# A change to a kernel

A Trainium2 kernel in raw Bass. Each change is traced through the code before it is run; then its result is given, and at the end why.

## The inputs

From the reference program:

~~~python
kernel_name = 'mk_perceiver_d2_seqx_r8_4d8f72'
~~~

The reference program's inputs, by name, type and shape:

~~~text
x: float32 [32, 64, 128]
ctx_1024: float32 [32, 128, 128]
mask_Bx1xSxS2_ik1: int32 [32, 1, 64, 128]
L0_xattn_WQ: float32 [128, 1024]
L0_xattn_WK: float32 [128, 1024]
L0_xattn_WV: float32 [128, 1024]
L0_xattn_WO: float32 [1024, 128]
L0_xattn_bO: float32 [128]
L0_attn_scale1: float32 [128]
L0_attn_scale2: float32 [128]
L0_attn_gamma: float32 [128]
L0_attn_qkv_w: float32 [384, 128]
L0_attn_proj_w: float32 [128, 128]
L0_attn_proj_b: float32 [128]
L0_attn_conv1_w: float32 [256, 128]
L0_attn_conv1_b: float32 [256]
L0_attn_conv2_w: float32 [128, 256]
L0_attn_conv2_b: float32 [128]
L0_ffn_router_w: float32 [128, 4]
L0_ffn_router_b: float32 [4]
L0_ffn_wq: float32 [4, 128, 128]
L0_ffn_bq: float32 [4, 128]
L0_ffn_wk: float32 [4, 128, 128]
L0_ffn_bk: float32 [4, 128]
L0_ffn_wv: float32 [4, 128, 128]
L0_ffn_bv: float32 [4, 128]
L0_ffn_wo: float32 [4, 128, 128]
L0_ffn_bo: float32 [4, 128]
L1_xattn_W_out: float32 [128, 128]
L1_xattn_b_out: float32 [128]
L1_attn_Wq: float32 [128, 128]
L1_attn_bq: float32 [128]
L1_attn_Wk: float32 [128, 128]
L1_attn_bk: float32 [128]
L1_attn_Wv: float32 [128, 128]
L1_attn_bv: float32 [128]
L1_attn_Wo: float32 [128, 128]
L1_attn_bo: float32 [128]
L1_attn_rel_emb: float32 [511, 8]
L1_ffn_ln1_weight: float32 [128]
L1_ffn_ln1_bias: float32 [128]
L1_ffn_ln2_weight: float32 [128]
L1_ffn_ln2_bias: float32 [128]
L1_ffn_qkv_weight: float32 [256, 128]
L1_ffn_proj_weight: float32 [128, 128]
L1_ffn_router_weight: float32 [128, 8]
L1_ffn_moe_w1: float32 [8, 128, 512]
L1_ffn_moe_w2: float32 [8, 512, 128]
~~~

## The kernel

This version passes the check below. Parts that the changes do not touch are left out, as marked.

~~~python
from contextlib import ExitStack
import concourse.bass as bass
from concourse import mybir
from concourse.alu_op_type import AluOpType as ALU
ACT = mybir.ActivationFunctionType
AX = mybir.AxisListType
F32 = mybir.dt.float32
BF16 = mybir.dt.bfloat16
I32 = mybir.dt.int32
U32 = mybir.dt.uint32
B, S, D = 32, 64, 128
KEYS = 128
HEADS = 16
HD = D // HEADS
DK = 64
P = 128
TILES = B * S // P
TB = P // S
# ... lines 19 to 23 left out
E1, TOPK, FFN = 8, 2, 512
CAP = 640
DENSE = 2
SLOTS = (E1 - DENSE) * CAP
# ... lines 28 to 51 left out
RCOLS = _at
# ... lines 53 to 59 left out
        self.par = (j // units) % 2
# ... lines 61 to 66 left out
def run_units(eng, units, tiles, step, tail=3, peel=2):
# ... lines 68 to 77 left out
def wait(eng, sem, value):
    if isinstance(value, int):
        if value <= 0:
            return
    else:
        assert value.min_val > 0, "a wait in a loop has to be on a count above zero"
    eng.wait_ge(sem, value)
# ... lines 85 to 91 left out
def bc(ap, shape):
    return ap.broadcast_to(shape)
def build(nc, A, out):
    es = ExitStack()
    with es:
        def sb(name, shape, dt=F32):
            return es.enter_context(nc.sbuf_tensor(name, shape, dt))
# ... lines 99 to 108 left out
        R = sb("R", [P, RCOLS])
        X = sb("X", [P, TILES, D])
# ... lines 111 to 118 left out
        def w(name, lo=0, n=None):
            o, width = OFF[name]
            return W[:, o + lo:o + (lo + n if n is not None else width)]
# ... lines 122 to 128 left out
        psO = es.enter_context(nc.psum_tensor("mixed", [P, 512], F32))
        psM = es.enter_context(nc.psum_tensor("misc", [P, 512], F32))
        def dram(name, shape, dt=F32):
            return nc.dram_tensor(name, shape, dt, kind="Internal").ap()
        shared = dict(nc=nc, A=A, out=out, es=es, early=early, sb=sb, sems=sems, W=W, R=R, X=X, XnT=XnT, ctx=ctx, ctxT=ctxT, nhalf=nhalf, rows5=rows5, rows6=rows6, rows7=rows7, w=w, row=row,
                     ident=ident, ps4=ps4, psS=psS, psT=psT, psO=psO, psM=psM, dram=dram)
        K = type("K", (), shared)
# ... lines 136 to 146 left out
def load(K):
    K.load = K.sems(K.es, "load_", "x weights ctxT ctx rows rest const")
def norm_stats(dve, stats, st6, mv, src, groups, var_ready):
    for t in range(TILES):
        last = dve.bn_stats(st6[:, t, :], src[:, t, :])
# ... lines 152 to 154 left out
        last = dve.bn_aggr(mv[:, t, :], st6[:, t, :])
        if (t + 1) % (TILES // groups) == 0:
            last.then_inc(var_ready, 1)
def group_stats(dve, s, st6, mv, src, g):
    tiles = range(4 * g, 4 * g + 4)
    for t in tiles:
        last = dve.bn_stats(st6[:, t, :], src[:, t, :])
# ... lines 162 to 164 left out
        last = dve.bn_aggr(mv[:, t, :], st6[:, t, :])
# ... lines 166 to 169 left out
        last = dve.tensor_scalar(xn[:, t, :], src[:, t, :], mv[:, t, 0:1], rstd[:, t:t + 1], ALU.subtract, ALU.mult)
    last.then_inc(s["normed"], 1)
def twice_scale(pool, K, s, mv, rstd, g):
    tiles = slice(4 * g, 4 * g + 4)
    pool.wait_ge(s["var"], g + 1)
    pool.tensor_scalar(rstd[:, 0, tiles], mv[:, tiles, 1], 1.0 + LN_EPS, LN_EPS ** 2, ALU.mult, ALU.add).then_inc(s["scaled"], 1)
    pool.wait_ge(s["scaled"], g + 1)
    pool.tensor_tensor(rstd[:, 0, tiles], rstd[:, 0, tiles], K.nhalf[:, tiles], ALU.pow).then_inc(s["rstd"], 1)
def layer_norm(K, tag, router=None, keep=None, src=None, affine=None):
# ... lines 179 to 182 left out
    with ExitStack() as st:
        s = K.sems(st, tag, "stats scaled var vareps rstd normed turned copied logits logitsout xT")
# ... lines 185 to 187 left out
        xT = sb("xT", [P, 2, G * P])
        with nc.Block() as block:
            @block.vector
            def _(dve):
                def logits(g):
                    dve.wait_ge(s["logits"], g + 1)
                    dve.tensor_copy(router[2][:, g * G:(g + 1) * G, :],
                                    K.psO[:, 0:G * router[1]].rearrange("p (g e) -> p g e", g=G)).then_inc(s["logitsout"], 1)
                norm_stats(dve, s["stats"], st6, mv, src, groups, s["var"])
                for g in range(groups):
# ... lines 198 to 201 left out
                    if affine is not None:
                        rows = xn[:, g * G:(g + 1) * G, :]
# ... lines 204 to 213 left out
            def _(pe):
                for g in range(groups):
# ... lines 216 to 220 left out
                    if router is not None:
                        pe.wait_ge(s["xT"], g + 1)
# ... lines 223 to 228 left out
            def _(act):
                for g in range(groups):
                    act.wait_ge(s["turned"], g + 1)
                    if router is not None:
                        wait(act, s["logits"], g - 1)
                        act.copy(xT[:, g % 2, :], K.psS[g % 2][:, 0:G * P]).then_inc(s["xT"], 1)
                    act.copy(K.XnT[:, g * G * P:(g + 1) * G * P], K.psS[g % 2][:, 0:G * P]).then_inc(s["copied"], 1)
            @block.gpsimd
            def _(pool):
                for g in range(groups):
                    tiles = slice(g * G, (g + 1) * G)
                    pool.wait_ge(s["var"], g + 1)
                    pool.tensor_scalar(rstd[:, tiles], mv[:, tiles, 1], LN_EPS, None, ALU.add).then_inc(s["vareps"], 1)
                    pool.wait_ge(s["vareps"], g + 1)
                    pool.tensor_tensor(rstd[:, tiles], rstd[:, tiles], K.nhalf[:, tiles], ALU.pow).then_inc(s["rstd"], 1)
UNIT_SEMS = "scored maxed shifted exped turned tcopied mixed recip normed "
class Attention:
    def __init__(self, K, st, s, tag, total, keys, scale, cols=UCOL):
        self.K, self.s, self.total, self.keys, self.scale, self.cols = K, s, total, keys, scale, cols
        self.groups = cols // keys
        nc = K.nc
        self.P = st.enter_context(nc.sbuf_tensor(tag + "P", [P, 2, cols], F32))
# ... lines 251 to 300 left out
def front(K, AQ, VO):
# ... lines 302 to 304 left out
    with ExitStack() as st:
# ... lines 306 to 309 left out
        products = [(left, right, dst, r, hh) for left, right, dst in (("WQT", "WKT", AQ), ("WVT", "WO", VO))
                    for r in range(2) for hh in range(2)]
        psW = [K.psT[:, 0:512], K.psT[:, 512:1024]]
        with nc.Block() as block:
            @block.sync
            def _(sp):
                sp.dma_start(K.X[:, :, :], K.A["x"].rearrange("t p d -> p t d")).then_inc(ld["x"], 16)
                sp.dma_start(K.W[:, 0:P], K.A["wpack"][:, 0:P]).then_inc(ld["x"], 16)
                sp.dma_start(K.W[:, P:EARLY], K.A["wpack"][:, P:EARLY]).then_inc(ld["weights"], 16)
                sp.dma_start(K.ctxT[:, :, :], K.A["ctxT"].rearrange("b d k -> d b k")).then_inc(ld["ctxT"], 16)
                sp.dma_start(K.ctx[:, :, :], K.A["ctx"].rearrange("b k d -> k b d")).then_inc(ld["ctx"], 16)
# ... lines 321 to 331 left out
            def _(pool):
                pool.memset(K.nhalf[:, :], -0.5).then_inc(ld["const"], 1)
                pool.wait_ge(ld["const"], 1)
                for g in range(groups):
                    tiles = slice(g * G, (g + 1) * G)
                    pool.wait_ge(s["var"], g + 1)
                    pool.tensor_scalar(rstd[:, tiles], mv[:, tiles, 1], LN_EPS, None, ALU.add).then_inc(s["vareps"], 1)
                    pool.wait_ge(s["vareps"], g + 1)
                    pool.tensor_tensor(rstd[:, tiles], rstd[:, tiles], K.nhalf[:, tiles], ALU.pow).then_inc(s["rstd"], 1)
            @block.tensor
            def _(pe):
                def product(i):
                    left, right, _, r, hh = products[i]
                    wait(pe, s["preout"], i - 1)
                    for c in range(4):
                        rows = slice(hh * 64, hh * 64 + 64)
                        last = pe.matmul(psW[i % 2][:, c * P:(c + 1) * P], w(left, (4 * r + c) * P, P)[rows, :],
                                         w(right, (4 * r + c) * P, P)[rows, :], start=True, stop=True)
# ... lines 350 to 365 left out
            def _(act):
# ... lines 367 to 369 left out
                for g in range(groups):
                    turned(g)
                    for i in (2 * g, 2 * g + 1):
                        _, _, dst, r, hh = products[i]
                        act.wait_ge(s["pre"], i + 1)
                        act.copy(dst[:, bass.ds(8 * r + hh, 4, 2), :],
                                 psW[i % 2].rearrange("p (c d) -> p c d", c=4)).then_inc(s["preout"], 1)
# ... lines 377 to 383 stand in the diff
        AQ = sb("AQ", [P, HEADS, D])
        VO = sb("VO", [P, HEADS, D])
        front(K, AQ, VO)
        xs = sb("xs", [P, 2, P])
        GT = sb("GT", [P, 2, TB, HEADS, S])
        cs = sb("cs", [KEYS, 2, D])
        blank = sb("blank", [P, CAP // P, ROW7])
# ... lines 391 to 395 left out
        M = K.psM
        at.reader = "read", 2
        ahead = [K.psM, K.psO]
        with nc.Block() as block:
            @block.sync
            def _(sp):
                sp.dma_start(K.R[:, :], K.A["rpack"].partition_broadcast(P)).then_inc(K.load["rows"], 16)
                sp.dma_start(K.W[:, EARLY:], K.A["wpack"][:, EARLY:]).then_inc(K.load["rest"], 16)
                sp.wait_ge(K.load["rest"], 16)
                sp.wait_ge(s["filled"], 2)
# ... lines 406 to 413 stand in the diff
                def tile_in(a):
                    if not a.inside(TOTAL):
                        return
                    wait(pool, s["gt"], 4 * (a.t - 1))
                    pool.tensor_copy(xs[:, a.par, :], K.XnT[:, bass.ds(a.t * P, P)]).then_inc(s["xin"], 1)
# ... lines 419 to 428 left out
                    pool.tensor_tensor(pr, pr, bc(rl[:, a.up, :].unsqueeze(2), [P, PAIRS, KEYS]), ALU.mult).then_inc(
                        s["scaled"], 1)
                def slots():
                    pool.memset(blank[:, :, :], 0.0).then_inc(s["filled"], 1)
                    pool.wait_ge(s["filled"], 1)
# ... lines 434 to 440 stand in the diff
                        tile_in(a.plus(2 * U))
                    context(a.plus(1))
                    scale(a.plus(1))
                    if a.n == 12:
                        slots()
# ... lines 446 to 453 left out
            def _(pe):
# ... lines 455 to 473 left out
                def read(a, r):
# ... lines 475 to 479 left out
                    if a.u == 1 and r == 0:
                        wait(pe, s["yout"], a.t)
                    pe.matmul(K.psO[:, :], cs[:, a.up, :], at.PT[:, a.up, r * 512:(r + 1) * 512], start=True,
                              stop=True).then_inc(s["read"], 1)
                def outputs(a):
# ... lines 485 to 488 left out
                    for h in range(HEADS):
                        last = pe.matmul(K.psO[:, 0:D], RT[:, a.par, h, :], VO[:, h, :], start=(h == 0), stop=(h == HEADS - 1))
# ... lines 491 to 510 left out
            def _(act):
# ... lines 512 to 520 left out
                def read(a, r):
# ... lines 522 to 525 left out
                    act.copy(RT[:, a.par, 8 * r:8 * r + 8, a.u * S:(a.u + 1) * S],
                             K.psO[:, :].rearrange("p (h q) -> p h q", h=8)).then_inc(s["rtout"], 1)
# ... lines 528 to 541 left out
            def _(dve):
# ... lines 543 to 551 left out
                def finish(a):
# ... lines 553 to 555 left out
                    dve.tensor_tensor(yb[:, a.par, :], K.psO[:, 0:D], K.row("bO"), ALU.add).then_inc(s["yout"], 1)
                    dve.wait_ge(s["yout"], a.t + 1)
# ... lines 558 to 566 left out
                dve.wait_ge(K.load["rows"], 16)
# ... lines 568 to 571 left out
def stage_linear(K):
    nc, w, row = K.nc, K.w, K.row
    G, GROUPS = 2, TILES // 2
    N = G * P
    K.Xmid = K.early.enter_context(nc.sbuf_tensor("Xmid", [P, TILES, D], F32))
    K.downG = K.early.enter_context(nc.sbuf_tensor("downG", [P, 2, D], F32))
    with ExitStack() as st:
# ... lines 579 to 593 left out
        with nc.Block() as block:
# ... lines 595 to 709 left out
            def _(act):
                def xT(a):
# ... lines 712 to 816 left out
def stage_mlp(K):
    nc, w, row = K.nc, K.w, K.row
    G, GROUPS = 2, TILES // 2
    N = G * P
    with ExitStack() as st:
        s = K.sems(st, "m2_", "weights ss scaled rs xn turned xnT h gelu y ya xsum")
# ... lines 823 to 825 left out
        xn, xnT, hT = sb("xn", [P, 2, G, D]), sb("xnT", [D, 2, N]), sb("hT", [P, 2, 2, N])
# ... lines 827 to 829 left out
        with nc.Block() as block:
# ... lines 831 to 890 left out
            def _(act):
                def xT(a):
# ... lines 893 to 897 left out
                def gelu(a):
# ... lines 899 to 901 left out
                    for c in range(2):
                        act.wait_ge(s["h"], 2 * a.n + c + 1)
                        act.activation(hT[:, a.par, c, :], pH[c][:, 0:N], ACT.Gelu, bias=w("conv1_b", c, 1)).then_inc(s["gelu"], 1)
# ... lines 905 to 910 left out
            def _(pe):
# ... lines 912 to 919 left out
                def up(a):
# ... lines 921 to 923 left out
                    for c in range(2):
                        wait(pe, s["gelu"], 2 * (a.n - 1) + c + 1)
                        pe.matmul(pH[c][:, 0:N], W1[:, c * P:(c + 1) * P], xnT[:, a.par, :], start=True,
                                  stop=True).then_inc(s["h"], 1)
                def down(a):
                    if not inside(a):
                        return
                    pe.wait_ge(s["gelu"], 2 * (a.n + 1))
# ... lines 932 to 955 left out
def next_norm(K):
    s = K.sems(K.es, "n5_", "stats var vareps rstd normed turned copied")
    st6, mv, rstd = K.rows5
    K.n5 = s, mv, rstd
# ... lines 960 to 969 left out
    def scale(pool, g):
        tiles = slice(4 * g, 4 * g + 4)
        pool.wait_ge(s["var"], g + 1)
        pool.tensor_scalar(rstd[:, tiles], mv[:, tiles, 1], LN_EPS, None, ALU.add).then_inc(s["vareps"], 1)
        pool.wait_ge(s["vareps"], g + 1)
        pool.tensor_tensor(rstd[:, tiles], rstd[:, tiles], K.nhalf[:, tiles], ALU.pow).then_inc(s["rstd"], 1)
    K.next_stats, K.next_scale = stats, scale
def stage_two_attentions(K):
    nc, w, row = K.nc, K.w, K.row
    K.late = K.sems(K.es, "late_", "context")
    next_norm(K)
    K.mask = K.early.enter_context(nc.sbuf_tensor("mask", [P, TILES, KEYS], I32))
    with ExitStack() as keep:
        rt = lambda n, sh, dt=F32: keep.enter_context(nc.sbuf_tensor("e3_" + n, sh, dt))
# ... lines 984 to 991 left out
        rx, ex, rank = rt("rx", [P, TILES]), rt("ex", [P, TILES, E0]), rt("rank", [P, TILES, E0])
        less, negm = rt("less", [P, TILES, E0, E0]), rt("negm", [P, TILES * E0])
        with ExitStack() as st:
# ... lines 995 to 1002 left out
            Pr, PT = sb("P", [P, 2, UCOL]), sb("PT", [P, 2, UCOL])
# ... lines 1004 to 1007 left out
            M = K.psM
# ... lines 1009 to 1021 left out
            with nc.Block() as block:
                @block.sync
                def _(sp):
                    sp.dma_start(K.mask[:, :, :], K.A["mask"].rearrange("t p k -> p t k")).then_inc(K.late["context"], 16)
                @block.gpsimd
                def _(pool):
# ... lines 1028 to 1051 left out
                    def rows_scale(g):
                        if g >= groups:
                            return
                        tiles = slice(g * G, (g + 1) * G)
                        pool.wait_ge(m["var"], g + 1)
                        pool.tensor_scalar(crs[:, tiles], cmv[:, tiles, 1], LN_EPS, None, ALU.add).then_inc(m["vareps"], 1)
                        pool.wait_ge(m["vareps"], g + 1)
                        pool.tensor_tensor(crs[:, tiles], crs[:, tiles], K.nhalf[:, tiles], ALU.pow).then_inc(m["rstd"], 1)
# ... lines 1060 to 1080 left out
                    for g in range(groups):
                        tiles = slice(g * G, (g + 1) * G)
                        pool.wait_ge(q["var"], g + 1)
                        pool.tensor_scalar(rstd[:, tiles], mv[:, tiles, 1], LN_EPS, None, ALU.add).then_inc(q["vareps"], 1)
                        pool.wait_ge(q["vareps"], g + 1)
                        pool.tensor_tensor(rstd[:, tiles], rstd[:, tiles], K.nhalf[:, tiles], ALU.pow).then_inc(q["rstd"], 1)
# ... lines 1087 to 1116 left out
                def _(pe):
# ... lines 1118 to 1164 left out
                    def score(n):
# ... lines 1166 to 1171 left out
                        tiles = [(r, b, slice(32 * r, 32 * r + 32), slice(64 * b, 64 * b + 64)) for b in range(TB) for r in range(4)]
# ... lines 1173 to 1222 left out
                    def rows_turn(tiles):
                        pe.wait_ge(m["normed"], tiles[-1] + 1)
# ... lines 1225 to 1227 left out
                    def wide_score(n):
# ... lines 1229 to 1239 left out
                        for b in range(TB):
                            for g in range(2):
                                rows = slice(64 * u + 32 * g, 64 * u + 32 * g + 32)
# ... lines 1243 to 1247 left out
                    def wide_out(t):
                        pe.wait_ge(c["oTc"], t + 1)
                        pe.matmul(K.psO[:, 384:384 + D], coT[:, :], w("W_outT"), start=True, stop=True).then_inc(c["wo"], 1)
# ... lines 1251 to 1321 left out
                def _(act):
# ... lines 1323 to 1371 left out
                    act.copy(neg[:, :, :, :], K.psO[:, 0:2 * P].rearrange("p (i b k) -> p i b k", i=2, b=TB)).then_inc(
# ... lines 1373 to 1396 left out
                def _(dve):
# ... lines 1398 to 1424 left out
                    def wide_mask(g):
# ... lines 1426 to 1428 left out
                        tiles = slice(g * G, (g + 1) * G)
                        dve.tensor_scalar(cneg[:, tiles, :], K.mask[:, tiles, :], 0.0, NEG1, ALU.is_equal, ALU.mult).then_inc(
# ... lines 1431 to 1463 left out
                    def wide_finish(t):
                        dve.wait_ge(c["wo"], t + 1)
                        wait(dve, c["xsum"], t - 1)
                        dve.tensor_tensor(ca[:, t % 2, :], K.psO[:, 384:384 + D], row("b_out"), ALU.add).then_inc(c["ysum"], 1)
# ... lines 1468 to 1484 left out
                    def finish(t):
# ... lines 1486 to 1488 left out
                        dve.tensor_tensor(ya[:, :], K.psO[:, 384:384 + D], yb[:, t % 2, :], ALU.add).then_inc(s["ysum"], 1)
# ... lines 1490 to 1564 left out
def stage_relative(K):
# ... lines 1566 to 1568 left out
    K.n6 = n6 = K.sems(K.es, "n6_", "stats var scaled rstd normed cols colsout turned copied")
    K.xn6 = K.es.enter_context(nc.sbuf_tensor("n6_xn", [P, TILES, D], F32))
    dist = K.dram("hbm_dist", (TILES, P, SPAN * HEADS))
    with ExitStack() as st:
# ... lines 1573 to 1576 left out
        GT, GROUPS = 4, TILES // 4
# ... lines 1578 to 1583 left out
        Pr, PT, mx = sb("P", [P, 2, UCOL]), sb("PT", [P, 2, UCOL]), sb("mx", [P, 2, HEADS])
# ... lines 1585 to 1590 left out
        with nc.Block() as block:
            @block.sync
            def _(sp):
                def store(t):
                    for i in range(4):
                        sp.wait_ge(s[f"zo{i}"], t + 1)
                    sp.dma_start(dist[t, :, :], Z[:, t % SLOTS5, :, :, :].rearrange("p i j h -> p (i j h)")).then_inc(
                        s[f"st{t % SLOTS5}"], 16)
                def load(t):
                    sp.wait_ge(s[f"st{t % SLOTS5}"], 16 * (t // SLOTS5 + 1))
                    wait(sp, s["biased"], t - AHEAD + 1)
                    wait(sp, s["added"], t - AHEAD + 1)
# ... lines 1603 to 1614 left out
            def _(pool):
                def constants():
                    blocks = w("blockmask").rearrange("p (a b) -> p a b", b=2)
                    pool.tensor_tensor(mask2[:, :], blocks[:, :, 0], blocks[:, :, 1], ALU.add).then_inc(s["const"], 1)
                    pool.tensor_scalar(rel[:, :], w("relT"), float(HD) ** 0.5, None, ALU.mult).then_inc(s["const"], 1)
# ... lines 1620 to 1645 left out
            def _(pe):
# ... lines 1647 to 1656 left out
                def group(g):
# ... lines 1658 to 1660 left out
                    pe.matmul(K.psO[:, :], w("WqT"), K.XnT[:, cols], start=True, stop=True).then_inc(s["q"], 1)
                    pe.matmul(K.psM[:, :], w("WkT"), K.XnT[:, cols], start=True, stop=True).then_inc(s["k"], 1)
# ... lines 1663 to 1674 left out
                def distances(t):
                    pe.wait_ge(s["qout"], t // GT + 1)
                    for i in range(4):
                        rows = slice(32 * i, 32 * i + 32)
# ... lines 1679 to 1684 left out
                def score(t):
# ... lines 1686 to 1689 left out
                    pe.matmul(K.psS[t % 2][:, 0:512].rearrange("p (i h k) -> p i k h", i=2, h=4), K.ident,
                              S2[:, t % AHEAD, 0:2, :, :], start=True, stop=False,
                              skip_group_check=True).then_inc(s["added"], 1)
                    pe.wait_ge(s["kin"], t + 1)
                    for b in range(TB):
                        for r in range(2):
                            rows = slice(64 * r, 64 * r + 64)
# ... lines 1697 to 1721 left out
                def oturn(t):
# ... lines 1723 to 1726 left out
                    pe.transpose(K.psM[:, 0:P], o[:, t % 2, :], K.ident).then_inc(s["oT"], 1)
                def out(t):
# ... lines 1729 to 1731 left out
                    pe.matmul(K.psM[:, P:P + D], oT[:, :], w("WoT"), start=True, stop=True).then_inc(s["wo"], 1)
# ... lines 1733 to 1756 left out
            def _(act):
# ... lines 1758 to 1764 left out
                def rows_out(g):
# ... lines 1766 to 1768 left out
                    act.copy(K.XnT[:, g * GT * P:(g + 1) * GT * P], K.psM[:, :]).then_inc(m["copied"], 1)
                rows_out(0)
                for g in range(GROUPS):
                    cols = slice(g * GT * P, (g + 1) * GT * P)
                    act.wait_ge(s["q"], g + 1)
                    act.activation(QT[:, cols], K.psO[:, :], ACT.Identity, bias=w("bq1")).then_inc(s["qout"], 1)
                    act.wait_ge(s["k"], g + 1)
                    act.activation(KT[:, cols], K.psM[:, :], ACT.Identity, bias=w("bk1")).then_inc(s["kout"], 1)
# ... lines 1777 to 1795 left out
                def outT(t):
# ... lines 1797 to 1800 left out
                    act.copy(oT[:, :], K.psM[:, 0:P]).then_inc(s["oTc"], 1)
# ... lines 1802 to 1806 left out
            def _(dve):
# ... lines 1808 to 1812 left out
                def values(g):
                    dve.wait_ge(s["v"], 2 * (g + 1))
                    dve.wait_ge(s["const"], 3)
                    dst = Vbd[:, g * GT:(g + 1) * GT, :, :, :, 0:HD].rearrange("p t b c h d -> p (t b c) h d")
# ... lines 1817 to 1865 left out
                def finish(t):
# ... lines 1867 to 1870 left out
                    dve.tensor_tensor(K.X[:, t, :], K.psM[:, P:P + D], K.X[:, t, :], ALU.add).then_inc(s["xsum"], 1)
# ... lines 1872 to 1880 left out
def norm_twice(K):
# ... lines 1882 to 1885 left out
    with ExitStack() as st:
        wb = st.enter_context(nc.sbuf_tensor("n6_wb", [D, 2], F32))
        grouped = K.XnT[:, :].rearrange("d (u b s) -> d u b s", u=TILES, b=4)
        with nc.Block() as block:
# ... lines 1890 to 1900 left out
            def _(pe):
                pe.transpose(K.psM[:, 0:P], K.row("ln1w"), K.ident)
                pe.transpose(K.psM[:, P:2 * P], K.row("ln1b"), K.ident).then_inc(s["cols"], 1)
# ... lines 1904 to 1910 left out
            def _(act):
                act.wait_ge(s["cols"], 1)
                act.copy(wb[:, :], K.psM[:, 0:2 * P].rearrange("p (a b) -> p a b", a=2)[:, :, 0]).then_inc(s["colsout"], 1)
# ... lines 1914 to 1919 left out
def moe_ahead(K):
    nc, es = K.nc, K.es
    K.late = K.sems(es, "moe_", "dense const")
    sb = lambda n, sh: es.enter_context(nc.sbuf_tensor("r7_" + n, sh, F32))
    M = type("M", (), {})
    M.xe, M.ye = K.xe, K.ye
    M.w1, M.w2 = sb("w1", [D, DENSE, FFN]), sb("w2", [P, DENSE, FFN // P, D])
    M.less, M.sparse, M.first = sb("less", [P, TILES, E1, E1]), sb("sparse", [P, E1]), sb("first", [P, E1])
    M.offs, M.spare = sb("offs", [P, TOPK, TILES, E1]), sb("spare", [P, TOPK, TILES])
    K.moe = M
def stage_causal(K):
# ... lines 1931 to 1933 left out
    K.H = K.es.enter_context(nc.sbuf_tensor("H", [P, TILES, D], F32))
    with ExitStack() as st:
# ... lines 1936 to 1940 left out
        K.n7 = n7 = K.sems(K.es, "n7_", "stats var vareps rstd normed cols colsout turned copied logits")
        st7, mv7, rs7 = K.rows7
        NB, G, T2 = NB6, 4, 2
        UNITS, GROUPS, GT = TILES // T2, TILES // 4, 4
# ... lines 1945 to 1948 left out
        Pr, PT, mx = sb("P", [P, 2, UCOL]), sb("PT", [P, 2, UCOL]), sb("mx", [P, 2, 32])
# ... lines 1950 to 1954 left out
        with nc.Block() as block:
            @block.sync
            def _(sp):
                FC = FFN // P
                sp.dma_start(A7.w1[:, :, :], bass.AP(K.A["w1"].tensor, 0, [[FFN, D], [D * FFN, DENSE], [1, FFN]])).then_inc(
                    K.late["dense"], 16)
                sp.dma_start(A7.w2[:, :, :, :], bass.AP(K.A["w2"].tensor, 0, [[FC * D, P], [FFN * D, DENSE], [1, FC * D]])).then_inc(
                    K.late["dense"], 16)
            @block.gpsimd
            def _(pool):
# ... lines 1965 to 1981 left out
                for k in range(TOPK):
                    pool.tensor_scalar(A7.spare[:, k, :], w("token"), float(SLOTS + k * N), None, ALU.add).then_inc(
# ... lines 1984 to 1997 left out
            def _(pe):
# ... lines 1999 to 2013 left out
                def score(n):
# ... lines 2015 to 2021 left out
                    for x in range(T2):
                        for b in range(NB):
                            for r in range(2):
                                rows = slice(64 * r, 64 * r + 64)
# ... lines 2026 to 2061 left out
                def out(g):
                    pe.wait_ge(s["oTc"], UNITS)
                    pe.wait_ge(s["shifted"], UNITS)
# ... lines 2065 to 2085 left out
            def _(act):
# ... lines 2087 to 2095 left out
                def tcopy(n):
                    if not 0 <= n < UNITS:
# ... lines 2098 to 2103 left out
                def exp(n):
                    if n >= UNITS:
                        return
                    act.wait_ge(s["shifted"], n + 1)
                    for half in range(2):
                        cols = slice(half * 512, (half + 1) * 512)
                        act.activation(Pr[:, n % 2, cols], Pr[:, n % 2, cols], ACT.Exp, scale=SCALE).then_inc(s["exped"], 1)
                def outT(n):
                    if not 0 <= n < UNITS:
                        return
                    act.wait_ge(s["oT"], n + 1)
                    act.copy(oT[:, T2 * n:T2 * (n + 1), :, :],
                             K.psM[:, 0:T2 * P].rearrange("p (u b s) -> p u b s", u=T2, b=NB)).then_inc(s["oTc"], 1)
                for n in range(UNITS + 2):
# ... lines 2118 to 2121 left out
            def _(dve):
# ... lines 2123 to 2126 left out
                for g in range(GROUPS):
                    dve.wait_ge(s["v"], g + 1)
                    dst = Vbd[:, g * GT:(g + 1) * GT, :, :, :, 0:HD].rearrange("p t b g j d -> p (t b g) j d")
                    dve.tensor_tensor(dst, bc(psV[g % 2].rearrange("p (x d) -> p x d", d=HD).unsqueeze(2), [P, 64, 4, HD]),
                                      bc(w("blockmask").unsqueeze(1).unsqueeze(3), [P, 64, 4, HD]), ALU.mult).then_inc(
                                          s["vout"], 1)
                def shift(n):
                    if n >= UNITS:
# ... lines 2135 to 2144 left out
                def normalise(n):
                    if not 0 <= n < UNITS:
# ... lines 2147 to 2149 left out
                    ps = K.psO[:, 0:288].rearrange("p (h e) -> p h e", e=HD + 1)
# ... lines 2151 to 2155 left out
                def finish(g):
                    tiles = slice(g * GT, (g + 1) * GT)
                    dve.wait_ge(s["wo"], g + 1)
                    dve.wait_ge(s["H"], 1)
                    dve.tensor_tensor(K.H[:, tiles, :],
                                      K.psS[g // 2][:, (g % 2) * 512:(g % 2 + 1) * 512].rearrange("p (t d) -> p t d", t=GT),
                                      K.H[:, tiles, :], ALU.add).then_inc(s["H"], 1)
                for n in range(UNITS + 2):
# ... lines 2164 to 2169 left out
def norm_route(K, xn, logits, affine):
# ... lines 2171 to 2173 left out
    with ExitStack() as st:
        s = K.n7
        _, mv, rstd = K.rows7
        with nc.Block() as block:
            @block.vector
            def _(dve):
# ... lines 2180 to 2183 left out
                dve.tensor_copy(logits[:, :, :], K.psO[:, 0:TILES * E1].rearrange("p (t e) -> p t e", t=TILES))
            @block.tensor
            def _(pe):
# ... lines 2187 to 2192 left out
                def route(g):
                    pe.wait_ge(s["copied"], g + 1)
                    for t in range(g * G, (g + 1) * G):
                        last = pe.matmul(K.psO[:, t * E1:(t + 1) * E1], K.XnT[:, t * P:(t + 1) * P], w("rw5"), start=True,
                                         stop=True)
                    return last
                pe.transpose(K.psM[:, 0:P], row("ln2w"), K.ident)
                pe.transpose(K.psM[:, P:2 * P], row("ln2b"), K.ident).then_inc(s["cols"], 1)
# ... lines 2201 to 2206 left out
            def _(act):
                act.wait_ge(s["cols"], 1)
                act.copy(affine[:, :], K.psM[:, 0:2 * P].rearrange("p (a b) -> p a b", a=2)[:, :, 0]).then_inc(s["colsout"], 1)
# ... lines 2210 to 2214 left out
def stage_moe(K):
    nc, w, row = K.nc, K.w, K.row
    M = K.moe
    xe, ye, sparse, offs, spare, less = M.xe, M.ye, M.sparse, M.offs, M.spare, M.less
    R, FC = CAP // P, FFN // P
    NS = E1 - DENSE
    with ExitStack() as keep:
        rt = lambda n, sh, dt=F32: keep.enter_context(nc.sbuf_tensor("f7_" + n, sh, dt))
        logits, rows = rt("logits", [P, TILES, E1]), rt("rows", [P, TILES, ROW7])
        affine = rt("affine", [D, 2])
# ... lines 2225 to 2231 stand in the diff
            slot, picked = sb("slot", [P, TOPK, TILES, E1]), sb("picked", [P, TOPK, TILES])
            into, gate = sb("into", [P, TOPK, TILES], U32), sb("gate", [P, TILES, DENSE])
            dT = sb("dT", [P, 4, FC, 512])
            xin, xT = sb("xin", [P, 2, R, ROW7]), sb("xT", [D, 2, CAP])
# ... lines 2236 to 2245 stand in the diff
            with nc.Block() as block:
                @block.sync
                def _(sp):
                    def weights(i):
                        if i >= NS:
                            return
                        e, par = DENSE + i, i % 2
# ... lines 2253 to 2259 stand in the diff
                        if i >= NS:
                            return
                        par = i % 2
                        wait(sp, s["xT"], i - 1)
                        sp.dma_start(xin[:, par, :, :], bass.AP(xe.tensor, i * (CAP * ROW7),
                                                                [[ROW7, P], [P * ROW7, R], [1, ROW7]])).then_inc(
                                                                    s[f"xin{par}"], 16)
                    weights(0)
                    weights(1)
                    sp.wait_ge(s["scattered"], 16 * TILES * TOPK)
                    rows_in(0)
                    rows_in(1)
                    for i in range(NS):
# ... lines 2273 to 2289 stand in the diff
                def _(dve):
                    ch = Chain(s["chain"])
                    ch.link(dve, dve.tensor_reduce(mx[:, :], logits[:, :, :], AX.X, ALU.max))
                    dve.tensor_tensor(ex[:, :, :], logits[:, :, :], bc(mx[:, :].unsqueeze(2), TE), ALU.subtract).then_inc(
                        s["shifted"], 1)
                    for e in range(E1):
                        le = logits[:, :, e:e + 1]
                        if e + 1 < E1:
                            last = dve.tensor_tensor(less[:, :, e + 1:, e], logits[:, :, e + 1:], bc(le, [P, TILES, E1 - e - 1]),
                                                     ALU.is_le)
                        if e:
                            last = dve.tensor_tensor(less[:, :, 0:e, e], logits[:, :, 0:e], bc(le, [P, TILES, e]), ALU.is_lt)
                    ch.link(dve, last)
                    ch.link(dve, dve.tensor_reduce(rank[:, :, :], less[:, :, :, :], AX.X, ALU.add))
                    dve.tensor_scalar(sel[:, :, :], rank[:, :, :], float(TOPK), None, ALU.is_lt).then_inc(s["counted"], 1)
# ... lines 2305 to 2312 stand in the diff
                    ch.link(dve, dve.tensor_reduce(mx[:, :], ex[:, :, :], AX.X, ALU.add))
                    ch.link(dve, dve.reciprocal(mx[:, :], mx[:, :]))
                    ch.link(dve, dve.tensor_tensor(ex[:, :, :], ex[:, :, :], bc(mx[:, :].unsqueeze(2), TE), ALU.mult))
                    dve.wait_ge(s["summed"], 1)
                    many = bc(pos.unsqueeze(1), KTE)
                    ch.link(dve, dve.tensor_tensor(slot[:, :, :, :], many, offs[:, :, :, :], ALU.add))
                    dve.scalar_tensor_tensor(gate[:, :, :], pos[:, :, 0:DENSE], float(CAP), ex[:, :, 0:DENSE], ALU.is_lt, ALU.mult)
                    dve.scalar_tensor_tensor(rows[:, :, D:D + NS], pos[:, :, DENSE:], float(CAP), ex[:, :, DENSE:], ALU.is_lt,
                                             ALU.mult)
                    ch.link(dve, dve.scalar_tensor_tensor(slot[:, :, :, :], many, float(CAP), slot[:, :, :, :], ALU.is_lt,
# ... lines 2323 to 2327 left out
                    def weigh_dense(u):
                        e, g = divmod(u, 4)
                        dve.wait_ge(s["dy"], u + 1)
                        if e == 0:
                            dve.wait_ge(s["placed"], 1)
                        wait(dve, s["dyout"], u - 3)
# ... lines 2334 to 2337 left out
                        last.then_inc(s["dyout"], 1)
                    def rows_in(i):
                        if i >= NS:
# ... lines 2341 to 2343 left out
                        dve.tensor_copy(ids[:, i, :], xin[:, par, :, D + NS + i])
                        dve.tensor_copy(wt[:, i, :], xin[:, par, :, D + i])
                        wait(dve, s["h"], FC * (i - 1))
                        dve.tensor_scalar(xT[:, par, :], K.psS[0][:, 0:CAP], affine[:, 0:1], affine[:, 1:2], ALU.mult,
                                          ALU.add).then_inc(s["xT"], 1)
                    for u in range(UNITS - 1):
                        weigh_dense(u)
                    rows_in(0)
                    weigh_dense(UNITS - 1)
# ... lines 2353 to 2374 stand in the diff
                    for t in range(TILES):
                        for k in range(TOPK):
# ... lines 2377 to 2384 stand in the diff
                def _(act):
                    act.wait_ge(s["shifted"], 1)
                    act.activation(ex[:, :, :], ex[:, :, :], ACT.Exp).then_inc(s["exped"], 1)
                    for u in range(UNITS):
                        wait(act, s["dy"], u - 3)
                        for f in range(FC):
                            act.wait_ge(s["dh"], FC * u + f + 1)
# ... lines 2392 to 2398 stand in the diff
                @block.tensor
                def _(pe):
                    def dense_up(u):
                        if u >= UNITS:
                            return
# ... lines 2404 to 2408 left out
                    def dense_down(u):
                        e, g = divmod(u, 4)
                        pe.wait_ge(s["dgelu"], FC * (u + 1))
                        wait(pe, s["dyout"], u - 1)
                        for i in range(4):
                            for f in range(FC):
                                last = pe.matmul(down_bank(u)[:, i * D:(i + 1) * D], dT[:, u % 4, f, i * P:(i + 1) * P],
                                                 M.w2[:, e, f, :], start=(f == 0), stop=(f == FC - 1))
                        last.then_inc(s["dy"], 1)
                    def positions():
                        pe.wait_ge(s["counted"], 1)
                        last = pe.matmul(pos, w("tri"), sel[:, :, :], start=True, stop=False, skip_group_check=True)
                        for t in range(TILES - 1):
                            n = TILES - 1 - t
                            last = pe.matmul(pos[:, t + 1:, :], w("ones"), bc(sel[:, t:t + 1, :], [P, n, E1]), start=False,
# ... lines 2424 to 2430 left out
                    def turn(i):
                        if i >= NS:
                            return
                        pe.wait_ge(s[f"xin{i % 2}"], 16 * (i // 2 + 1))
                        wait(pe, s["xT"], i)
                        for r in range(R):
                            last = pe.transpose(K.psS[0][:, r * P:(r + 1) * P], xin[:, i % 2, r, 0:D], K.ident)
                        last.then_inc(s["turned"], 1)
                    for u in range(UNITS):
                        if u == UNITS - 1:
                            pe.wait_ge(s["dgelu"], FC * UNITS)
# ... lines 2442 to 2444 left out
                    for i in range(NS):
                        par = i % 2
                        pe.wait_ge(s["xT"], i + 1)
                        pe.wait_ge(s[f"w1in{par}"], 16 * (i // 2 + 1))
                        for f in range(FC):
                            wait(pe, s["gelu"], FC * i + f - 1)
                            if (i, f) == (0, 1):
                                pe.wait_ge(s["dyout"], UNITS)
                            for lo, n in ((0, 512), (512, CAP - 512)):
                                last = pe.matmul(psH[f % 2][:, lo:lo + n], w1[:, par, f * P:(f + 1) * P],
                                                 xT[:, par, lo:lo + n], start=True, stop=True)
                            last.then_inc(s["h"], 1)
                        turn(i + 1)
                        pe.wait_ge(s["gelu"], FC * (i + 1))
# ... lines 2459 to 2471 stand in the diff
    from concourse.bass_utils import run_bass_kernel_spmd as run
    I = {k: np.asarray(v) for k, v in inputs.items()}
    f = np.float32
    def chunked(a, n):
        return a.reshape(n, P, -1).transpose(1, 0, 2).reshape(P, -1)
# ... lines 2477 to 2480 left out
    pack = {
# ... lines 2482 to 2491 left out
        "token": (p[:, None] + P * np.arange(16)[None, :]).astype(f),
# ... lines 2493 to 2506 left out
    rows = {"bO": "L0_xattn_bO", "gamma": "L0_attn_gamma", "proj_b": "L0_attn_proj_b", "conv2_b": "L0_attn_conv2_b",
# ... lines 2508 to 2510 left out
    arrays = {
# ... lines 2512 to 2514 left out
        "w1": I["L1_ffn_moe_w1"], "w2": I["L1_ffn_moe_w2"].reshape(E1, FFN // P, P, D).transpose(0, 2, 1, 3),
        "wpack": np.concatenate([pack[n] for n, _ in PACK], 1),
        "rpack": np.concatenate([I[rows[n]].reshape(-1) for n, _ in ROWS]),
# ... lines 2518 to 2526 left out
~~~

## The check

Each version is built for the chip and then run in the instruction-level simulator with its race detector on. The run must end, and the outputs must be finite and agree with the reference within bounds. A version can fail by a data race, a semaphore race, a deadlock, NaN or inf, wrong values, a read of memory that it has not written, or a refusal by the build. The simulator fills memory that was never written with NaN and refuses most reads of bytes that still belong to an earlier tile.

## Change 1, to the kernel above

~~~diff
--- before.py
+++ after.py
@@ -377,7 +377,7 @@
 def stage_cross_wide(K):
     nc, w = K.nc, K.w
     K.xe = K.dram("hbm_slots", (SLOTS + TOPK * TILES * P, ROW7))
-    K.ye = K.dram("hbm_results", (TOPK * TILES * P + SLOTS, D))
+    K.ye = K.dram("hbm_results", ((TOPK + 1) * TILES * P + SLOTS, D))
     with ExitStack() as st:
         s = K.sems(st, "c1_", UNIT_SEMS + "filled preset chain cin gt gtout read rtout scaled y yout xin")
         sb = lambda n, sh, dt=F32: st.enter_context(nc.sbuf_tensor("c1_" + n, sh, dt))
@@ -406,8 +406,8 @@
                 for i in range(E1 - DENSE):
                     sp.dma_start(K.xe[i * CAP:(i + 1) * CAP, :].rearrange("(r p) d -> p r d", p=P), blank[:, :, :]).then_inc(
                         s["preset"], 16)
-                sp.dma_start(K.ye[0:TOPK * TILES * P, :].rearrange("(r p) d -> p r d", p=P),
-                             bc(blank[:, 0:1, 0:D], [P, TOPK * TILES, D])).then_inc(s["preset"], 16)
+                sp.dma_start(K.ye[0:(TOPK + 1) * TILES * P, :].rearrange("(r p) d -> p r d", p=P),
+                             bc(blank[:, 0:1, 0:D], [P, (TOPK + 1) * TILES, D])).then_inc(s["preset"], 16)
                 sp.wait_ge(s["preset"], 16 * (E1 - DENSE + 1))
             @block.gpsimd
             def _(pool):
@@ -434,7 +434,7 @@
                     pool.wait_ge(K.load["rest"], 16)
                     for i in range(E1 - DENSE):
                         last = pool.tensor_scalar(blank[:, :, D + E1 - DENSE + i], w("token")[:, 0:CAP // P],
-                                                  float(TOPK * TILES * P + i * CAP), None, ALU.add)
+                                                  float((TOPK + 1) * TILES * P + i * CAP), None, ALU.add)
                     last.then_inc(s["filled"], 1)
                 def step(a):
                     if a.u == 0:
@@ -2225,7 +2225,7 @@
         norm_route(K, rows[:, :, 0:D], logits, affine)
         with ExitStack() as st:
             s = K.sems(st, "e7_", "chain shifted exped counted summed placed scattered dh dgelu dy dyout xin0 xin1 w1in0 "
-                                  "w1in1 w2in0 w2in1 turned xT h gelu y yout back0 back1 back2 back3 loaded0 loaded1 loaded2 loaded3 added stored")
+                                  "w1in1 w2in0 w2in1 turned xT h gelu y yout back0 back1 back2 back3 loaded0 loaded1 loaded2 loaded3 last0 last1 last2 last3 added stored")
             sb = lambda n, sh, dt=F32: st.enter_context(nc.sbuf_tensor("e7_" + n, sh, dt))
             mx, ex, rank = sb("mx", [P, TILES]), sb("ex", [P, TILES, E1]), sb("rank", [P, TILES, E1])
             sel, pick = sb("sel", [P, TILES, E1]), sb("pick", [P, TOPK, TILES, E1])
@@ -2236,10 +2236,11 @@
             w1, w2 = sb("w1", [D, 2, FFN]), sb("w2", [P, 2, FC, D])
             hT, yo = sb("hT", [P, 2, FC, CAP]), sb("yo", [P, 2, R, D])
             ids, wt = sb("ids", [P, NS, R], U32), sb("wt", [P, NS, R])
-            Y = dT[:, 0:TOPK, :, :].rearrange("p k f n -> p k (f n)").rearrange("p k (t d) -> p k t d", d=D)
+            Y = dT[:, 0:TOPK + 1, :, :].rearrange("p k f n -> p k (f n)").rearrange("p k (t d) -> p k t d", d=D)
             psH = [K.psS[1], K.psT]
             up_bank = lambda f: K.psS[f // 2][:, (f % 2) * 512:(f % 2 + 1) * 512]
             down_bank = lambda u: K.psT[:, (u % 2) * 512:(u % 2 + 1) * 512]
+            result_bank = lambda n: (K.psM if n % 2 else K.psO)[:, (n // 2 % 4) * D:(n // 2 % 4 + 1) * D]
             UNITS = DENSE * 4
             TE, KTE = [P, TILES, E1], [P, TOPK, TILES, E1]
             pos = K.psO[:, 0:P].rearrange("p (t e) -> p t e", t=TILES)
@@ -2253,7 +2254,7 @@
                         wait(sp, s["h"], FC * (i - 1))
                         sp.dma_start(w1[:, par, :], bass.AP(K.A["w1"].tensor, e * (D * FFN), [[FFN, D], [1, FFN]])).then_inc(
                             s[f"w1in{par}"], 16)
-                        wait(sp, s["y"], i - 1)
+                        wait(sp, s["y"], R * (i - 1))
                         sp.dma_start(w2[:, par, :, :], bass.AP(K.A["w2"].tensor, e * (FFN * D),
                                                                [[FC * D, P], [D, FC], [1, D]])).then_inc(s[f"w2in{par}"], 16)
                     def rows_in(i):
@@ -2273,17 +2274,21 @@
                         rows_in(i + 2)
                         weights(i + 2)
                     for b in range(4):
-                        sp.wait_ge(s[f"back{b}"], 16 * R * ((NS - b + 3) // 4))
-                    sp.wait_ge(s["y"], NS)
-                    back = ye[0:TOPK * TILES * P, :].rearrange("(k t p) d -> p k t d", k=TOPK, p=P)
+                        sp.wait_ge(s[f"back{b}"], 16 * R * ((NS - 1 - b + 3) // 4))
+                    sp.wait_ge(s["dy"], UNITS)
+                    back = ye[0:(TOPK + 1) * TILES * P, :].rearrange("(k t p) d -> p k t d", k=TOPK + 1, p=P)
                     for g in range(4):
                         tiles = slice(4 * g, 4 * g + 4)
                         for k in range(TOPK):
                             sp.dma_start(Y[:, k, tiles, :], back[:, k, tiles, :]).then_inc(s[f"loaded{g}"], 16)
+                    sp.wait_ge(s[f"back{(NS - 1) % 4}"], 16 * R * ((NS - 1) // 4 + 1))
+                    for g in range(4):
+                        tiles = slice(4 * g, 4 * g + 4)
+                        sp.dma_start(Y[:, TOPK, tiles, :], back[:, TOPK, tiles, :]).then_inc(s[f"last{g}"], 16)
                     dst = K.out.rearrange("(t b) q d -> (b q) t d", b=TB)
                     for g in range(4):
                         tiles = slice(4 * g, 4 * g + 4)
-                        sp.wait_ge(s["added"], TOPK * (g + 1))
+                        sp.wait_ge(s["added"], TOPK * 4 + g + 1)
                         sp.dma_start(dst[:, tiles, :], K.X[:, tiles, :]).then_inc(s["stored"], 16)
                     sp.wait_ge(s["stored"], 16 * 4)
                 @block.vector
@@ -2305,8 +2310,9 @@
                     for k in range(TOPK):
                         dve.scalar_tensor_tensor(pick[:, k, :, :], rank[:, :, :], float(k), bc(sparse[:, :].unsqueeze(1), TE),
                                                  ALU.is_equal, ALU.mult)
-                    dve.scalar_tensor_tensor(rows[:, :, D + NS:], rank[:, :, DENSE:], float(TILES * P),
-                                             bc(w("token").unsqueeze(2), [P, TILES, NS]), ALU.mult, ALU.add)
+                    dve.scalar_tensor_tensor(rows[:, :, D + NS:D + 2 * NS - 1], rank[:, :, DENSE:E1 - 1], float(TILES * P),
+                                             bc(w("token").unsqueeze(2), [P, TILES, NS - 1]), ALU.mult, ALU.add)
+                    dve.tensor_scalar(rows[:, :, D + 2 * NS - 1], w("token"), float(TOPK * TILES * P), None, ALU.add)
                     dve.wait_ge(s["exped"], 1)
                     dve.wait_ge(s["counted"], 1)
                     ch.link(dve, dve.tensor_tensor(ex[:, :, :], ex[:, :, :], sel[:, :, :], ALU.mult))
@@ -2353,22 +2359,25 @@
                     for i in range(NS):
                         par = i % 2
                         rows_in(i + 1)
-                        dve.wait_ge(s["y"], i + 1)
                         dve.wait_ge(s["xT"], i + 1)
                         if i >= 2:
                             dve.wait_ge(s[f"back{(i - 2) % 4}"], 16 * R * ((i - 2) // 4 + 1))
-                        dve.tensor_tensor(yo[:, par, 0:4, :], K.psO[:, :].rearrange("p (r d) -> p r d", r=4),
-                                          bc(wt[:, i, 0:4].unsqueeze(2), [P, 4, D]), ALU.mult)
-                        dve.tensor_scalar(yo[:, par, 4, :], K.psM[:, 0:D], wt[:, i, 4:5], None, ALU.mult).then_inc(
-                            s["yout"], 1)
+                        for r in range(R):
+                            dve.wait_ge(s["y"], R * i + r + 1)
+                            dve.tensor_scalar(yo[:, par, r, :], result_bank(R * i + r), wt[:, i, r:r + 1], None, ALU.mult).then_inc(
+                                s["yout"], 1)
+                    dve.wait_ge(s["dyout"], UNITS)
                     for g in range(4):
                         tiles = slice(4 * g, 4 * g + 4)
                         dve.wait_ge(s[f"loaded{g}"], 32)
-                        dve.wait_ge(s["dyout"], UNITS)
                         for k in range(TOPK):
                             dve.tensor_tensor(K.X[:, tiles, :], K.X[:, tiles, :], Y[:, k, tiles, :], ALU.add).then_inc(
                                 s["added"], 1)
                             dve.wait_ge(s["added"], TOPK * g + k + 1)
+                    for g in range(4):
+                        tiles = slice(4 * g, 4 * g + 4)
+                        dve.wait_ge(s[f"last{g}"], 16)
+                        dve.tensor_tensor(K.X[:, tiles, :], K.X[:, tiles, :], Y[:, TOPK, tiles, :], ALU.add).then_inc(s["added"], 1)
                 @block.gpsimd
                 def _(pool):
                     pool.wait_ge(s["placed"], 1)
@@ -2377,8 +2386,8 @@
                             pool.indirect_dma_start(xe, bass.IndirectOffsetOnAxis(ap=into[:, k, t:t + 1], axis=0),
                                                     rows[:, t, :], None).then_inc(s["scattered"], 16)
                     for i in range(NS):
-                        pool.wait_ge(s["yout"], i + 1)
                         for r in range(R):
+                            pool.wait_ge(s["yout"], R * i + r + 1)
                             pool.indirect_dma_start(ye, bass.IndirectOffsetOnAxis(ap=ids[:, i, r:r + 1], axis=0),
                                                     yo[:, i % 2, r, :], None).then_inc(s[f"back{i % 4}"], 16)
                 @block.scalar
@@ -2392,7 +2401,7 @@
                             act.activation(dT[:, u % 4, f, :], up_bank(f), ACT.Gelu).then_inc(s["dgelu"], 1)
                     for i in range(NS):
                         par = i % 2
-                        wait(act, s["y"], i - 1)
+                        wait(act, s["y"], R * (i - 1))
                         for f in range(FC):
                             act.wait_ge(s["h"], FC * i + f + 1)
                             act.activation(hT[:, par, f, :], psH[f % 2][:, 0:CAP], ACT.Gelu).then_inc(s["gelu"], 1)
@@ -2459,13 +2468,12 @@
                         pe.wait_ge(s[f"w2in{par}"], 16 * (i // 2 + 1))
                         if i == 0:
                             pe.wait_ge(s["placed"], 1)
-                        wait(pe, s["yout"], i)
                         for r in range(R):
-                            dst = K.psO[:, r * D:(r + 1) * D] if r < 4 else K.psM[:, 0:D]
+                            wait(pe, s["yout"], R * i + r - 1)
                             for f in range(FC):
-                                last = pe.matmul(dst, hT[:, par, f, r * P:(r + 1) * P], w2[:, par, f, :],
+                                last = pe.matmul(result_bank(R * i + r), hT[:, par, f, r * P:(r + 1) * P], w2[:, par, f, :],
                                                  start=(f == 0), stop=(f == FC - 1))
-                        last.then_inc(s["y"], 1)
+                            last.then_inc(s["y"], 1)
 def kernel(**inputs):
     import numpy as np
     import concourse.bacc as bacc
~~~

### Trace

**Step 1. Hunks in order.**
- `K.ye` grows to (2+1)·16·128 + SLOTS rows.
- The preset DMA zeroes three planes, with source view [P, 48, D].
- Empty-slot ids in `blank` are based at 3·2048.
- Semaphores `last0..3` are added.
- `Y` covers `dT` slots 0..2. `result_bank(n)` picks `psM` or `psO` by parity, at one of four D-wide slots.
- `w2` loads wait on `y` in units of R.
- SP waits for experts 0..4 and for `dy`, loads planes 0 and 1, then waits for expert 5 and loads plane 2. `added` thresholds change.
- `rows` gets an id for expert 7 in plane 2.
- DVE scales one result block at a time and adds in two phases.
- Pool waits per block, ACT's `y` wait is scaled, and PE waits and increments per block.

Constants: TILES 16, NS 6, R 5, FC 4, UNITS 8, SLOTS 3840.

**Step 2. Can any scatter index leave `ye` or hit the wrong plane?** `ye` has 6144 + 3840 = 9984 rows. Blank ids are `(TOPK + 1) * TILES * P + i * CAP` plus token: the largest is 6144 + 3200 + 639 = 9983, in bounds. The token slice is `[:, 0:5]`, matching the five blocks of `blank`. For experts 2..6 the id is rank·2048 + token. Only a token that picked that expert (rank 0 or 1) lands in its slots, so the range is 0..4095. Expert 7 uses `float(TOPK * TILES * P)`, giving 4096..6143. The shapes are five columns, D+6 to D+10, from rank columns 2..6, then column D+11, which `ids` reads at `D + NS + i` for i = 5. The added `tensor_scalar` takes [P,16] from `w("token")` and writes [P,16] at a stride, both SBUF fp32. No column is left unwritten.

**Step 3. Is every row that SP reads initialised?** The preset writes `ye[0:6144]` from columns 0:D of `blank`, which the memset zeroes and the id writes do not touch. It increments `preset` once, so seven DMAs still meet `16 * (E1 - DENSE + 1)` = 112. Rows that no expert writes in plane 2 therefore read as zero, and each sparse result lands in exactly one plane. The sum X + Y0 + Y1 + Y2 keeps the same terms.

**Step 4. Can PE and DVE meet in one PSUM bank?** PE writes block n after `wait(pe, s["yout"], R * i + r - 1)`, that is, yout ≥ n−1.
- n = 0, 1: values −1 and 0, skipped; banks psO and psM.
- n = 2: yout ≥ 1, so block 0 in psO has been read.
- n = 13 (i=2, r=3): yout ≥ 12, so blocks 0..11 are finished. Block 11 was psM's previous occupant, and DVE may be reading block 12 in psO.
- n = 29: yout ≥ 28, so block 27 is finished.

DVE reads n only at `y` ≥ n+1, when PE may be writing n+1 in the other bank. The PSUM page demands exactly this separation by bank. `start=(f == 0)` clears a whole bank's bits, but the bank's earlier group was finished two blocks ago.

At the first writes, `pos` occupies psO. PE still waits `placed` before block 0. The exact line that increments `placed` is left out, but the same gate guarded psO and psM before. Transposes use psS[0] and up products use psS[1] and psT, so they stay clear.

**Step 5. Do the rescaled `y` counts free buffers at the right time?** `hT` for expert i reuses i−2's half, and ACT waits R·(i−1): for i = 2 that is 5, meaning expert 0's five blocks. For i = 5 it is 20, experts 0..3. The `w2` wait uses the same numbers, and i = 0 and 1 give −5 and 0, which `wait` skips. No `y` wait in the printed lines keeps the old unit.

**Step 6. `yo`, `wt` and the scatters.** DVE writes `yo[:, par, r, :]` after the `back` wait for i−2: i = 2 needs back0 ≥ 80, i = 5 needs back3 ≥ 80. Block r is read by Pool only at yout ≥ 5i + r + 1, and DVE's next write is another r. The VectorE page warns that a same-engine read of a [P,1] value can be stale. `wt[:, i]` is written before the `xT` increment, and `dve.wait_ge(s["xT"], i + 1)` stands before its use. `ids` precedes the same increment and reaches Pool through `yout`.

**Step 7. Can the reordered waits lock?** At i, DVE runs `rows_in(i + 1)` before any `y` wait. That needs `turn(i+1)`, which PE issues before down(i). PE at block 5i+2 needs yout 5i+1, which DVE gives after y 5i+1, already posted. PE's next up needs xT i+2, already issued by DVE. Pool needs only `yout`. SP's last `weights(5)` needs y 20, reachable with weights 0..4 loaded. No cycle appears.

**Step 8. Are the early loads of `Y` safe in SBUF?** `Y` aliases `dT`, whose last reader is dense down. `sp.wait_ge(s["dy"], UNITS)` covers all eight units, and `dy` is attached to the last matmul of each unit. The removed `y` wait protected nothing else in `dT`, because experts use `hT`.

**Step 9. Are they safe in DRAM?** The thresholds 16·5·((8−b)//4) give 160, 80, 80, 80 for b = 0..3, covering experts 0..4. Can expert 5's scatters help fill back1's 80? DVE at i = 3 waits back1 ≥ 80 before producing expert 3's blocks, so expert 1 has landed long before expert 5 issues. Back0 is staged alike by i = 2. No partial fill can deceive SP.

Expert 5's scatters may fly while planes 0 and 1 are read. By step 2 they address rows 4096..6143 or 9344..9983 only, disjoint from the loads' 0..4095. The DMA page's warning about unordered DMAs concerns shared bytes, and there are none here. Whether the detector follows actual indices or the whole `ye` view is not shown; this is the remaining doubt. Plane 2 is read after back1 ≥ 16·5·2 = 160, which is all of expert 5.

**Step 10. Final sums and stores.** Each `loaded{g}` gets two DMAs, 32; each `last{g}` gets one, 16. The first phase makes `added` 8, and its last wait is 2·3+1+1 = 8, so the plane-2 adds see finished X. They raise `added` to 9..12, and SP waits 8+g+1 before storing group g. `dyout` is waited before the first add to X. Four more semaphores sit against the 256 on the core, of which some are reserved; the stage's named list becomes 37.

**Step 11. Weighing.** No certain fault was found. The riskiest new access is the load of planes 0 and 1 beside expert 5's scatters. It is closed by `dve.tensor_scalar(rows[:, :, D + 2 * NS - 1], ... float(TOPK * TILES * P) ...)` together with the enlarged blank base. A pass is forecast; a DRAM race report is the leading alternative.

Verdict before the run: it passes the check (chance of passing: 77 in 100).

### Result

The version passed the check. It also gave the right result on a Trainium2 chip.

## Why change 1 passed

A near version failed with a data race:

~~~text
PsumBankConflict: PSUM bank conflict (core 0): PE WRITE(mixed) and the earlier DVE READ(mixed) both use PSUM bank 6, partitions 0-31, and nothing orders them: the earlier instruction is DVE instruction #1421 and engine PE is only synchronized with DVE instructions through #1420.
[cut]
~~~

From that version to this one:

~~~diff
--- before.py
+++ after.py
@@ -2241,5 +2241,5 @@
             up_bank = lambda f: K.psS[f // 2][:, (f % 2) * 512:(f % 2 + 1) * 512]
             down_bank = lambda u: K.psT[:, (u % 2) * 512:(u % 2 + 1) * 512]
-            result_bank = lambda r: (K.psM if r % 2 else K.psO)[:, (r // 2) * D:(r // 2 + 1) * D]
+            result_bank = lambda n: (K.psM if n % 2 else K.psO)[:, (n // 2 % 4) * D:(n // 2 % 4 + 1) * D]
             UNITS = DENSE * 4
             TE, KTE = [P, TILES, E1], [P, TOPK, TILES, E1]
@@ -2365,5 +2365,5 @@
                         for r in range(R):
                             dve.wait_ge(s["y"], R * i + r + 1)
-                            dve.tensor_scalar(yo[:, par, r, :], result_bank(r), wt[:, i, r:r + 1], None, ALU.mult).then_inc(
+                            dve.tensor_scalar(yo[:, par, r, :], result_bank(R * i + r), wt[:, i, r:r + 1], None, ALU.mult).then_inc(
                                 s["yout"], 1)
                     dve.wait_ge(s["dyout"], UNITS)
@@ -2472,5 +2472,5 @@
                             wait(pe, s["yout"], R * i + r - 1)
                             for f in range(FC):
-                                last = pe.matmul(result_bank(r), hT[:, par, f, r * P:(r + 1) * P], w2[:, par, f, :],
+                                last = pe.matmul(result_bank(R * i + r), hT[:, par, f, r * P:(r + 1) * P], w2[:, par, f, :],
                                                  start=(f == 0), stop=(f == FC - 1))
                             last.then_inc(s["y"], 1)
~~~

The easiest place to break was the change of expert. R is 5, an odd number, and PE may run one block ahead: `wait(pe, s["yout"], R * i + r - 1)` leaves the previous block's DVE read possibly unfinished. Consecutive blocks must therefore use different PSUM banks. The deciding rule is the PSUM page's: guard by bank and quadrant, not by address.

`result_bank(R * i + r)` with `n % 2` alternates without a break: block 4 is in `psO`, block 5 in `psM`, block 6 in `psO`. When block n is written, yout ≥ n−1 shows that block n−2, the bank's last occupant, has been read.

The near version used `result_bank(r)`, so r = 4 of one expert and r = 0 of the next both chose `psO`. At block 5 PE waits only for yout ≥ 4, while DVE may still be reading block 4 (columns 256–383) and PE writes columns 0–127 of the same bank. The message fits: PE write and DVE read are both in `mixed`, with PE synchronized through #1420 and the read being #1421, one short. It does not say which expert boundary, but only such a boundary fits: the diff changes nothing except which bank and columns a block uses, and within one expert `r % 2` already keeps neighbouring blocks in different banks.

The trace in hindsight. Step 4 decided it: its blocks 2, 13 and 29 give thresholds 1, 12 and 28 against previous occupants 0, 11 and 27, which recount correctly. It never ran an expert boundary such as 4 to 5, but its parity argument covers that case. 

Step 9's doubt came to nothing in the simulator: expert 5's scatters beside the early loads raised no report, though the pass does not show whether the detector follows the actual indices. The chip's right result agrees with this but does not prove the ordering. Step 4 rested on the left-out increment of `placed`, and step 2's claim that only picking tokens land in an expert's slots rested on slot lines partly left out.

To carry over. When a per-block handshake lets PE run one block ahead of the PSUM reader, check that the bank choice still alternates where the inner loop restarts, above all when its trip count is odd; disjoint columns of one bank do not help.
